# A change to a kernel

A Trainium2 kernel in raw Bass. Each change is traced through the code before it is run; then its result is given, and at the end why.

## The inputs

From the reference program:

~~~python
kernel_name = 'mk_sandwich_d1_jaxref_r4_f4a655'
~~~

The reference program's inputs, by name, type and shape:

~~~text
L0_attn_x: float32 [4, 1024, 256]
L0_attn_norm_w: float32 [256]
L0_attn_in_proj_w: float32 [256, 1024]
L0_attn_conv_w: float32 [512, 1, 4]
L0_attn_dt_w: float32 [512, 512]
L0_attn_dt_b: float32 [512]
L0_attn_A_log: float32 [512, 16]
L0_attn_B_w: float32 [512, 16]
L0_attn_C_w: float32 [512, 16]
L0_attn_D_skip: float32 [512]
L0_attn_out_proj_w: float32 [512, 256]
L0_ffn_gate_w: float32 [256, 8]
L0_ffn_Wg: float32 [8, 256, 704]
L0_ffn_Wu: float32 [8, 256, 704]
L0_ffn_Wd: float32 [8, 704, 256]
L0_ffn_Sg: float32 [256, 352]
L0_ffn_Su: float32 [256, 352]
L0_ffn_Sd: float32 [352, 256]
~~~

## The kernel

This version passes the check below. Parts that the changes do not touch are left out, as marked.

~~~python
from contextlib import ExitStack
import concourse.bass as bass
from concourse import mybir
F32 = mybir.dt.float32
I32 = mybir.dt.int32
U32 = mybir.dt.uint32
ALU = mybir.AluOpType
ACT = mybir.ActivationFunctionType
AX = mybir.AxisListType
P = 128
DM = 256
DI = 512
NS = 16
TAPS = 4
E = 8
TOPK = 2
FI = 704
SI = 352
NTOK = 4096
CH = 512
NCH = NTOK // CH
J = CH // P
KD = DM // P
ND = DI // P
# ... lines 25 to 30 stand in the diff
FIT = [(t * P, min(P, FI - t * P)) for t in range((FI + P - 1) // P)]
NSI = len(SIT)
# ... lines 33 to 46 left out
    for loop in range(-2, NCH + 2):
# ... lines 48 to 52 left out
def build(nc, x, norm_w, in_proj_w, conv_w, dt_w, dt_b, A_log, B_w, C_w, D_skip, out_proj_w,
          gate_w, Wg, Wu, Wd, Sg, Su, Sd, out):
# ... lines 55 to 64 stand in the diff
        def sbp(name, shape, dt=F32):
# ... lines 66 to 84 stand in the diff
        def bank(name):
            return ctx.enter_context(nc.psum_tensor(name, [P, 512], F32))
# ... lines 87 to 89 left out
        w_out = sb("w_out", [P, ND, DM])
# ... lines 91 to 107 left out
        st = sb("st", [P, J, 6])
        mv = sb("mv", [P, J, 2])
        va = sb("va", [P, J])
        r0 = sb("r0", [P, J])
        tn = sb("tn", [P, J])
# ... lines 113 to 123 left out
        bb = sb("bb", [P, NB, CH])
        hh = sb("hh", [P, 2, ND, CH])
        hl = sb("hl", [P, NS, ND])
        hs = sb("hs", [P, 2, CH])
        yT = [sb(f"yT{i}", [P, J, DI]) for i in range(2)]
        xr = sb("xr", [P, J, DM])
        st2 = sb("st2", [P, J, 6])
        mv2 = sb("mv2", [P, J, 2])
        va2 = sb("va2", [P, J])
        r2 = sb("r2", [P, J])
# ... lines 134 to 140 stand in the diff
        ix = sb("ix", [P, J, E], U32)
        ixf = sb("ixf", [P, J, TOPK])
        oh = sb("oh", [P, TOPK, J, E])
        mm_ = sb("mm_", [P, J + 1, E])
# ... lines 145 to 151 stand in the diff
        posl = sb("posl", [P, J, TOPK], U32)
        sgs = sb("sgs", [P, NSI, CH])
        sh = on
        cnt = sb("cnt", [P, E])
        cnti = sb("cnti", [P, E], I32)
        nti = sb("nti", [P, E], I32)
# ... lines 158 to 175 stand in the diff
        A = [bank(f"A{i}") for i in range(NQ)]
        full = [sem(f"full{i}") for i in range(NQ)]
        free = [sem(f"free{i}") for i in range(NQ)]
        s_w = sem("s_w"); s_w2 = sem("s_w2"); s_c = sem("s_c"); s_id = sem("s_id"); s_cst = sem("s_cst"); s_an = sem("s_an")
        s_x = sem("s_x"); s_p0v = sem("s_p0v"); s_p0r = sem("s_p0r"); s_p0n = sem("s_p0n"); s_xn = sem("s_xn")
        s_ln = sem("s_ln"); s_sil = sem("s_sil"); s_ssil = sem("s_ssil"); s_dt = sem("s_dt"); s_u = sem("s_u")
        s_bb = sem("s_bb"); s_bs = sem("s_bs"); s_bl = [sem(f"s_bl{i}") for i in range(NR)]; s_a = sem("s_a"); s_scan = sem("s_scan")
        s_ht = sem("s_ht"); s_y = sem("s_y"); s_hl = sem("s_hl")
        s_xr = sem("s_xr"); s_o1 = sem("s_o1"); s_o2 = sem("s_o2"); s_o3 = sem("s_o3"); s_x1 = sem("s_x1")
        s_l1 = sem("s_l1"); s_l2 = sem("s_l2"); s_l3 = sem("s_l3"); s_xf = sem("s_xf"); s_x1s = sem("s_x1s")
        s_hd = sem("s_hd"); s_ex = sem("s_ex"); s_ln0 = sem("s_ln0"); s_ln1 = sem("s_ln1"); s_ln2 = sem("s_ln2")
# ... lines 187 to 193 stand in the diff
            return full[PLACE[name, c][0]]
        def freesem(name, c):
# ... lines 196 to 206 left out
        def summed(e, m):
            if m % J:
                e.wait_ge(s_y, (J - 1) * (m // J) + m % J)
            else:
# ... lines 211 to 229 stand in the diff
                    e.wait_ge(s_xn, J * c)
                e.dma_start(xp[:], rows_of(x_rows, c)).then_inc(s_x, 16)
        def sp_proj(e, k, c):
            if k == 37:
                emptied(e, "bT", c)
                e.dma_start(b_d[c * NS:(c + 1) * NS, :], bT[0:NS, :]).then_inc(s_bs, 16)
        def sp_post(e, k, c):
            if k == 1:
                e.dma_start(xr[:], rows_of(x_rows, c)).then_inc(s_xr, 16)
            if k == 35:
                e.wait_ge(s_x1, c + 1)
                e.dma_start(rows_of(x1_d, c), xr[:]).then_inc(s_x1s, 16)
            if k == SLOTS - 1:
                e.wait_ge(s_xf, J * (c + 1))
                e.wait_ge(s_x1s, 16 * (c + 1))
        def sp_row(e, c, n):
# ... lines 246 to 250 left out
            e.dma_start(br[:, n % NR, :], b_d[c * NS + n:c * NS + n + 1, :].broadcast_to([P, CH])).then_inc(s_bl[n % NR], 16)
        def sp_main(e, c, k):
            if k % ND == 0:
                n = k // ND + AHEAD_ROW // ND
                if n < NS:
# ... lines 256 to 261 stand in the diff
            e.dma_start(w_gt[:], gate_w.rearrange("(k p) n -> p k n", p=P)).then_inc(s_w2, 16)
            e.dma_start(w_sg[:], Sg.rearrange("(k p) n -> p k n", p=P)).then_inc(s_w2, 16)
            e.dma_start(w_su[:], Su.rearrange("(k p) n -> p k n", p=P)).then_inc(s_w2, 16)
            for t, (i0, n) in enumerate(SIT):
                e.dma_start(w_sd[0:n, t, :], Sd[i0:i0 + n, :]).then_inc(s_w2, 16)
# ... lines 267 to 488 left out
        def act_post(e, k, c):
# ... lines 490 to 495 left out
            if k == 25:
                e.wait_ge(s_o1, c + 1)
                e.activation(r2[:], va2[:], ACT.Ln).then_inc(s_ln1, 1)
                e.wait_ge(s_ln1, c + 1)
                e.activation(r2[:], r2[:], ACT.Exp, scale=-0.5).then_inc(s_o2, 1)
            if k == 32:
                e.wait_ge(s_o3, c + 1)
                for j in range(J):
                    i = e.activation(on[:, j, :], on[:, j, :], ACT.Identity, scale=r2[:, j:j + 1], bias=nmr2[:, j:j + 1])
                i.then_inc(s_on, 1)
            if k == 39:
                e.wait_ge(s_l1, c + 1)
                e.activation(r2[:], va2[:], ACT.Ln).then_inc(s_ln2, 1)
                e.wait_ge(s_ln2, c + 1)
                e.activation(r2[:], r2[:], ACT.Exp, scale=-0.5).then_inc(s_l2, 1)
            if k == 45:
                if c:
# ... lines 513 to 519 stand in the diff
                    e.copy(xfT[:, h, :], at(f"xfT{h}", c)[:]).then_inc(freesem(f"xfT{h}", c), 1)
            if k == 58:
                e.wait_ge(s_m, c + 1)
                e.activation(e2[:], dif[:], ACT.Exp).then_inc(s_e2, 1)
# ... lines 524 to 590 left out
        def dve_post(e, k, c):
# ... lines 592 to 635 left out
            if k == 56:
                e.wait_ge(s_cr, 4 * c + 3)
                for kk in range(TOPK):
                    i = e.tensor_tensor(oh[:, kk, :, :], iota_e[:].unsqueeze(1).broadcast_to([P, J, E]),
                                        ixf[:, :, kk:kk + 1].broadcast_to([P, J, E]), ALU.is_equal)
                i.then_inc(s_cr, 1)
            if k == 59:
                filled(e, "rank", c)
                e.tensor_tensor(pos8[:], at("rank", c)[:, 0:J * E].rearrange("p (j e) -> p j e", e=E),
                                base[:].unsqueeze(1).broadcast_to([P, J, E]), ALU.add).then_inc(s_cp, 1)
            if k == 60:
                e.wait_ge(s_cp, 3 * c + 1)
                e.tensor_tensor(base[:], base[:], at("rank", c)[:, J * E:(J + 1) * E], ALU.add).then_inc(freesem("rank", c), 1)
            if k == 62:
# ... lines 650 to 656 stand in the diff
            for t, (i0, n) in enumerate(SIT):
                if k == (60, 61, SLOTS + 1)[t]:
                    e.wait_ge(s_ssil, NSI * c + t + 1)
                    filled(e, f"su{t}", c)
                    e.tensor_tensor(sgs[0:n, t, :], sgs[0:n, t, :], at(f"su{t}", c)[0:n, :], ALU.mult).then_inc(freesem(f"su{t}", c), 1)
        def dve_scan(e, c, k):
# ... lines 663 to 673 left out
            e.tensor_tensor_scan(hh[:, n % 2, d, :], bA[g % NA][:], bb[:, k % NB, :], hl[:, n, d:d + 1] if c % 2 else 0.0,
                                 ALU.mult, ALU.add).then_inc(s_scan, 1)
        def dve_sum(e, c, k):
# ... lines 677 to 683 left out
            if n == 1:
                if d == 1:
                    emptied(e, "bc", c)
                e.tensor_scalar(yy[:, d, :], bH[g % NH][:], cm, None, ALU.mult).then_inc(s_y, 1)
            else:
                summed(e, g - 2 * ND)
                e.scalar_tensor_tensor(out=yy[:, d, :], in0=bH[g % NH][:], scalar=cm, in1=yy[:, d, :],
                                       op0=ALU.mult, op1=ALU.add).then_inc(s_y, 1)
        def table_ends(e):
# ... lines 693 to 695 left out
            e.tensor_copy(tif[:], tii[:]).then_inc(s_te, 1)
            e.wait_ge(s_te, 1)
            e.tensor_scalar(padf[:], base[:], iopf[:, 0:1], None, ALU.add)
            e.tensor_tensor(cnt[:], base[:], capf[:], ALU.subtract).then_inc(s_te, 1)
            e.wait_ge(s_te, 2)
            e.tensor_copy(padi[:], padf[:]).then_inc(s_pad, 1)
            e.tensor_scalar(cnti[:], cnt[:], float(P - 1), None, ALU.add).then_inc(s_te, 1)
            e.wait_ge(s_te, 3)
            e.tensor_single_scalar(nti[:], cnti[:], P.bit_length() - 1, ALU.arith_shift_right).then_inc(s_te, 1)
            e.wait_ge(s_te, 4)
# ... lines 706 to 734 stand in the diff
                if c:
                    e.wait_ge(s_xn, J * c)
                e.tensor_scalar(va[:], mv[:, :, 1], 1.0 + EPS_RMS, EPS_LN * EPS_RMS, ALU.mult, ALU.add).then_inc(s_p0v, 1)
            if k == 54:
                newton(e, s_p0r, s_nx, s_p0n, c, mv, va, r0, tn, nmr)
        def pool_proj(e, k, c):
            par = c % 2
            if k == 5:
                if c:
                    filled(e, "cv3", c - 1)
                if c % 2:
                    e.tensor_copy(xin[:, :, 0:TAPS - 1], xin[:, :, CH:CH + TAPS - 1]).then_inc(s_hd, 1)
                else:
                    e.memset(xin[:, :, 0:TAPS - 1], 0.0).then_inc(s_hd, 1)
            for m in range(ND):
                if k == (43, 47, 51, 56)[m]:
                    e.wait_ge(s_ln, ND * c + m + 1)
                    e.tensor_tensor(dt[par][:, m, :], dt[par][:, m, :], u[par][:, m, :], ALU.add).then_inc(s_dt, 1)
                if k == (44, 48, 52, 57)[m]:
                    e.wait_ge(s_dt, ND * c + m + 1)
                    emptied(e, f"cv{m}", c)
                    e.tensor_tensor(u[par][:, m, :], dt[par][:, m, :], xc[par][:, m, :], ALU.mult).then_inc(s_u, 1)
        def pool_post(e, k, c):
            if k == 24:
                e.wait_ge(s_co, 3 * c + 3)
                if c:
                    e.wait_ge(s_xf, J * c)
                e.tensor_scalar(va2[:], mv2[:, :, 1], 1.0, EPS_LN, ALU.mult, ALU.add).then_inc(s_o1, 1)
            if k == 28:
                newton(e, s_o2, s_no, s_o3, c, mv2, va2, r2, tn2, nmr2)
            if k == 37:
                e.wait_ge(s_cl, 2 * c + 2)
                e.tensor_scalar(va2[:], mv2[:, :, 1], 1.0, EPS_LN, ALU.mult, ALU.add).then_inc(s_l1, 1)
            if k == 41:
                newton(e, s_l2, s_nl, s_l3, c, mv2, va2, r2, tn2, nmr2)
            if k == 55:
# ... lines 771 to 776 stand in the diff
            if k == 61:
                e.wait_ge(s_e2, c + 1)
                e.tensor_scalar(e2p[:], e2[:], 1.0, None, ALU.add)
                e.wait_ge(s_cp, 3 * c + 1)
                for kk in range(TOPK):
                    i = e.tensor_tensor(prd[:, kk, :, :], oh[:, kk, :, :], pos8[:], ALU.mult)
                i.then_inc(s_cp, 1)
            if k == SLOTS:
                e.wait_ge(s_cp, 3 * c + 3)
# ... lines 786 to 795 stand in the diff
                e.tensor_tensor(xr[:].rearrange("p j d -> p (j d)"), xr[:].rearrange("p j d -> p (j d)"),
                                on[:].rearrange("p j d -> p (j d)"), ALU.add).then_inc(s_x1, 1)
            for j in range(J):
# ... lines 799 to 804 stand in the diff
        def pool_input(e, c, k):
# ... lines 806 to 813 left out
            e.tensor_tensor(bb[:, k % NB, :], u[c % 2][:, d, :], br[:, n % NR, :], ALU.mult).then_inc(s_bb, 1)
# ... lines 815 to 821 left out
        def pool_last(e, c, n):
            e.wait_ge(s_scan, c * SLOTS + n * ND + ND)
            e.tensor_copy(hl[:, n, :], hh[:, n % 2, :, CH - 1]).then_inc(s_hl, 1)
        block = ctx.enter_context(nc.Block())
        @block.sync
        def _(e):
# ... lines 828 to 834 left out
            e.dma_start(dskip[:], D_skip.rearrange("(k p) -> p k", p=P), allow_slow_non_contiguous=True).then_inc(s_w, 16)
# ... lines 836 to 841 stand in the diff
                for k in range(SLOTS):
# ... lines 843 to 848 left out
                    if loop + 2 < NCH:
# ... lines 850 to 855 stand in the diff
            e.memset(below[:], 1.0).then_inc(s_c, 1)
            e.memset(ones[:], 1.0).then_inc(s_c, 1)
            e.memset(zro[:], 0.0).then_inc(s_c, 1)
            e.memset(one8[:], 1.0).then_inc(s_c, 1)
            e.memset(mm_[:, J, :], 0.0).then_inc(s_c, 1)
            e.iota(iota_i[:], [[1, E]], base=0, channel_multiplier=0).then_inc(s_c, 1)
            e.iota(capi[:], [[CAP, E]], base=0, channel_multiplier=0).then_inc(s_c, 1)
# ... lines 863 to 871 stand in the diff
                    for k in range(AHEAD_POOL):
# ... lines 873 to 886 left out
            e.wait_ge(s_pad, 1)
            for x_ in range(E):
                e.indirect_dma_start(out=xs_d, out_offset=bass.IndirectOffsetOnAxis(ap=padi[:, x_:x_ + 1], axis=0),
                                     in_=zro[:], in_offset=None).then_inc(s_padd, 16)
# ... lines 891 to 893 left out
        def _(e):
# ... lines 895 to 900 left out
            for loop in range(-2, NCH + 2):
# ... lines 902 to 904 left out
                for k in range(SLOTS):
# ... lines 906 to 916 left out
                    if loop + 2 < NCH:
# ... lines 918 to 924 stand in the diff
                    if 0 <= loop < NCH or loop == NCH and k < ND:
# ... lines 926 to 935 left out
                    if loop + 2 < NCH:
                        pe_lead(e, k, loop + 2)
        @block.vector
        def _(e):
            e.wait_ge(s_c, 10)
            e.wait_ge(s_w, 16 * 8)
            for k in range(KD):
                i = e.tensor_scalar(w_in[:, k, :], w_in[:, k, :], w_nm[:, k:k + 1], None, ALU.mult)
# ... lines 944 to 950 stand in the diff
            i.then_inc(s_cst, 1)
            e.wait_ge(s_cst, 4)
            for loop in range(-2, NCH + 2):
                for k in range(SLOTS):
# ... lines 955 to 966 left out
                    if loop == NCH + 1 and k == 4:
# ... lines 968 to 974 stand in the diff
        def bank(name):
# ... lines 976 to 1017 stand in the diff
            for f in range(2):
                for k in range(KD):
                    i = e.matmul(banks[f][:, 0:FH], xtT[:, t % 2, k, :], w[:, bass.ds(ex * (KD * FI) + (k * FI + f * FH), FH)],
# ... lines 1021 to 1033 left out
        def pe_turn_h(e, t):
# ... lines 1035 to 1038 left out
            for q, (i0, n) in enumerate(FIT):
                b, o = (bHA, q) if q < NB4 else (bHB, q - NB4)
# ... lines 1041 to 1051 stand in the diff
            e.wait_ge(s_kb, t + 1)
            if t:
                e.wait_ge(s_yt, t)
            else:
                e.wait_ge(s_zr, 2)
            for q in range(NF):
# ... lines 1058 to 1145 stand in the diff
            n = NF - 1
            for x_ in range(E):
                o = x_ * KD * FI
                e.dma_start(w_g[:, o:o + KD * FI].rearrange("p (k n) -> p k n", k=KD), Wg[x_].rearrange("(k p) n -> p k n", p=P)).then_inc(s_wt, 16)
                e.dma_start(w_u[:, o:o + KD * FI].rearrange("p (k n) -> p k n", k=KD), Wu[x_].rearrange("(k p) n -> p k n", p=P)).then_inc(s_wt, 16)
                o = x_ * NF * DM
# ... lines 1152 to 1183 stand in the diff
            ex = None
            for t in range(NT + 1):
                last = ex
                if t < NT:
# ... lines 1188 to 1202 left out
        def _(e):
            for t in range(-1, NT + 1):
# ... lines 1205 to 1211 left out
                if t >= 1:
                    e.wait_ge(s_th, t)
                    if t >= 3:
                        e.wait_ge(s_dn, t - 2)
                    e.copy(hT[:, (t - 1) % 2, 0:NB4, :].rearrange("p k q -> p (k q)"), bHA[:]).then_inc(s_ka, 1)
                if t + 1 < NT:
                    e.wait_ge(s_tx, t + 2)
                    if t + 1 >= 2:
# ... lines 1220 to 1237 stand in the diff
                        e.wait_ge(s_dn, t - 2)
                    for q in range(NB4, NF):
# ... lines 1240 to 1242 left out
                if t < NT:
# ... lines 1244 to 1247 left out
                    for f in range(2):
                        i = e.tensor_tensor(hm[:, t % 2, f * FH:(f + 1) * FH], sgm[:, t % 2, f * FH:(f + 1) * FH], bU[f][:, 0:FH], ALU.mult)
                    i.then_inc(s_h, 1)
                if t:
# ... lines 1252 to 1260 stand in the diff
def kernel(**inputs):
    import numpy as _np
# ... lines 1263 to 1275 left out
~~~

## The check

Each version is built for the chip and then run in the instruction-level simulator with its race detector on. The run must end, and the outputs must be finite and agree with the reference within bounds. A version can fail by a data race, a semaphore race, a deadlock, NaN or inf, wrong values, a read of memory that it has not written, or a refusal by the build. The simulator fills memory that was never written with NaN and refuses most reads of bytes that still belong to an earlier tile.

## Change 1, to the kernel above

~~~diff
--- before.py
+++ after.py
@@ -25,6 +25,9 @@
 SLOTS = NS * ND
 CAP = NTOK + P
 NT = NTOK * TOPK // P + E - 1
+RW = DM + 8
+TOK, P1, P2, I1 = DM, DM + 1, DM + 2, DM + 3
+SPARE = E * CAP
 EPS_LN = 1e-5
 EPS_RMS = 1e-6
 SIT = [(t * P, min(P, SI - t * P)) for t in range((SI + P - 1) // P)]
@@ -55,10 +58,9 @@
     x_rows = x.rearrange("b t d -> (b t) d")
     out_rows = out.rearrange("b t d -> (b t) d")
     x1_d = nc.dram_tensor("x1_scratch", (NTOK, DM), F32).ap()
-    sh_d = nc.dram_tensor("shared_scratch", (NTOK, DM), F32).ap()
-    xs_d = nc.dram_tensor("expert_in_scratch", (E * CAP, DM), F32).ap()
+    sh_d = nc.dram_tensor("sum_scratch", (NTOK + P, DM), F32).ap()
+    xs_d = nc.dram_tensor("expert_in_scratch", (SPARE + E * P, RW), F32).ap()
     b_d = nc.dram_tensor("b_scratch", (NCH * NS, CH), F32).ap()
-    ys_d = nc.dram_tensor("expert_out_scratch", (NT * P, DM), F32).ap()
     with ExitStack() as top:
         def sem(name):
             return top.enter_context(nc.semaphore(name))
@@ -66,19 +68,28 @@
             return top.enter_context(nc.sbuf_tensor(name, shape, dt))
         ident = sbp("ident", [P, P])
         base = sbp("base", [P, E])
-        posi = sbp("posi", [P, NTOK // P, TOPK], U32)
-        posa = sbp("posa", [P, NTOK // P, TOPK])
-        expa = sbp("expa", [P, NTOK // P, TOPK])
-        gat = sbp("gat", [P, NTOK // P, TOPK])
         padi = sbp("padi", [P, E], U32)
         iota_e = sbp("iota_e", [P, E])
-        off = sbp("off", [P, E])
+        te = sbp("te", [P, NT + 1])
         tab = sbp("tab", [1, 2, NT + 1], I32)
         phase1(nc, sem, x_rows, norm_w, in_proj_w, conv_w, dt_w, dt_b, A_log, B_w, C_w, D_skip,
-               out_proj_w, gate_w, Sg, Su, Sd, b_d, x1_d, sh_d, xs_d, ident, base, posa, expa, gat, padi, iota_e, off, tab)
-        phase2(nc, sem, Wg, Wu, Wd, x1_d, sh_d, xs_d, ys_d, out_rows, ident, iota_e, off, posa, expa, posi, gat, tab)
+               out_proj_w, gate_w, Sg, Su, Sd, b_d, x1_d, sh_d, xs_d, ident, base, padi, iota_e, te, tab)
+        phase2(nc, sem, Wg, Wu, Wd, x1_d, sh_d, xs_d, out_rows, ident, te, tab)
+def newton(e, s_in, s_chain, s_out, c, m, v, r, t, nm):
+    n = 4 * c
+    e.wait_ge(s_in, c + 1)
+    e.tensor_scalar(nm[:], m[:, :, 0], -1.0, None, ALU.mult)
+    e.tensor_tensor(t[:], r[:], r[:], ALU.mult).then_inc(s_chain, 1)
+    e.wait_ge(s_chain, n + 1)
+    e.tensor_tensor(t[:], t[:], v[:], ALU.mult).then_inc(s_chain, 1)
+    e.wait_ge(s_chain, n + 2)
+    e.tensor_scalar(t[:], t[:], -0.5, 1.5, ALU.mult, ALU.add).then_inc(s_chain, 1)
+    e.wait_ge(s_chain, n + 3)
+    e.tensor_tensor(r[:], r[:], t[:], ALU.mult).then_inc(s_chain, 1)
+    e.wait_ge(s_chain, n + 4)
+    e.tensor_tensor(nm[:], nm[:], r[:], ALU.mult).then_inc(s_out, 1)
 def phase1(nc, sem, x_rows, norm_w, in_proj_w, conv_w, dt_w, dt_b, A_log, B_w, C_w, D_skip,
-           out_proj_w, gate_w, Sg, Su, Sd, b_d, x1_d, sh_d, xs_d, ident, base, posa, expa, gat, padi, iota_e, off, tab):
+           out_proj_w, gate_w, Sg, Su, Sd, b_d, x1_d, sh_d, xs_d, ident, base, padi, iota_e, te, tab):
     with ExitStack() as ctx:
         def sb(name, shape, dt=F32):
             return ctx.enter_context(nc.sbuf_tensor(name, shape, dt))
@@ -134,7 +145,7 @@
         tn2 = sb("tn2", [P, J])
         nmr2 = sb("nmr2", [P, J])
         on = sb("on", [P, J, DM])
-        xf = sb("xf", [P, J, DM])
+        xf = sb("xf", [P, J, RW])
         xfT = sb("xfT", [P, KD, CH])
         lg = sb("lg", [P, J, E])
         mx = sb("mx", [P, J, E])
@@ -145,7 +156,6 @@
         dif = sb("dif", [P, J])
         e2 = sb("e2", [P, J])
         e2p = sb("e2p", [P, J])
-        p1 = sb("p1", [P, J])
         pos8 = sb("pos8", [P, J, E])
         prd = sb("prd", [P, TOPK, J, E])
         posf = sb("posf", [P, J, TOPK])
@@ -158,18 +168,17 @@
         ntf = sb("ntf", [P, E])
         one8 = sb("one8", [P, E])
         cum = sb("cum", [P, E])
-        tot = sb("tot", [1, 1])
         capf = sb("capf", [P, E])
-        tii = sb("tii", [1, NT + 1], I32)
-        tif = sb("tif", [1, NT + 1])
-        ge = sb("ge", [1, NT + 1, E - 1])
-        gn = sb("gn", [1, NT + 1, E - 1])
-        te = sb("te", [1, NT + 1])
+        tii = sb("tii", [P, NT + 1], I32)
+        tif = sb("tif", [P, NT + 1])
+        ge = sb("ge", [P, NT + 1, E])
+        gn = sb("gn", [1, NT + 1, E])
+        tr = sb("tr", [1, NT + 1])
         tp = sb("tp", [1, NT + 1])
         iop = sb("iop", [P, 1], I32)
         iopf = sb("iopf", [P, 1])
         padf = sb("padf", [P, E])
-        zro = sb("zro", [P, DM])
+        zro = sb("zro", [P, RW])
         bA = [bank(f"bA{i}") for i in range(NA)]
         bH = [bank(f"bH{i}") for i in range(NH)]
         bY = bank("bY")
@@ -187,7 +196,7 @@
         s_cx = sem("s_cx"); s_nx = sem("s_nx"); s_co = sem("s_co"); s_no = sem("s_no"); s_cl = sem("s_cl"); s_nl = sem("s_nl")
         s_cr = sem("s_cr"); s_cp = sem("s_cp"); s_te = sem("s_te"); s_on = sem("s_on"); s_rt = sem("s_rt"); s_hs = sem("s_hs"); s_ya = sem("s_ya"); s_y0 = sem("s_y0")
         s_m = sem("s_m"); s_e2 = sem("s_e2"); s_pos = sem("s_pos"); s_sc = sem("s_sc"); s_shs = sem("s_shs")
-        s_pad = sem("s_pad"); s_padd = sem("s_padd")
+        s_pad = sem("s_pad"); s_padd = sem("s_padd"); s_z = sem("s_z"); s_tk = sem("s_tk")
         def at(name, c):
             return A[PLACE[name, c][0]]
         def fullsem(name, c):
@@ -211,19 +220,6 @@
                 e.wait_ge(s_hs, m // J + 1)
         def rows_of(d, c):
             return d[c * CH:(c + 1) * CH, :].rearrange("(j p) d -> p j d", p=P)
-        def newton(e, s_in, s_chain, s_out, c, m, v, r, t, nm):
-            n = 4 * c
-            e.wait_ge(s_in, c + 1)
-            e.tensor_scalar(nm[:], m[:, :, 0], -1.0, None, ALU.mult)
-            e.tensor_tensor(t[:], r[:], r[:], ALU.mult).then_inc(s_chain, 1)
-            e.wait_ge(s_chain, n + 1)
-            e.tensor_tensor(t[:], t[:], v[:], ALU.mult).then_inc(s_chain, 1)
-            e.wait_ge(s_chain, n + 2)
-            e.tensor_scalar(t[:], t[:], -0.5, 1.5, ALU.mult, ALU.add).then_inc(s_chain, 1)
-            e.wait_ge(s_chain, n + 3)
-            e.tensor_tensor(r[:], r[:], t[:], ALU.mult).then_inc(s_chain, 1)
-            e.wait_ge(s_chain, n + 4)
-            e.tensor_tensor(nm[:], nm[:], r[:], ALU.mult).then_inc(s_out, 1)
         def sp_lead(e, k, c):
             if k == 44:
                 if c:
@@ -256,6 +252,11 @@
                     sp_row(e, c, n)
                 elif c + 1 < NCH:
                     sp_row(e, c + 1, n - NS)
+        def spare_rows(e):
+            e.wait_ge(s_id, 3)
+            e.dma_start(sh_d[NTOK:NTOK + P, :], zro[:, 0:DM]).then_inc(s_z, 16)
+            for x_ in range(E):
+                e.dma_start(xs_d[SPARE + x_ * P:SPARE + (x_ + 1) * P, :], zro[:]).then_inc(s_z, 16)
         def late_weights(e):
             e.dma_start(w_dt[:], dt_w.rearrange("(k p) n -> p k n", p=P)).then_inc(s_w2, 16)
             e.dma_start(w_out[:], out_proj_w.rearrange("(k p) n -> p k n", p=P)).then_inc(s_w2, 16)
@@ -513,7 +514,7 @@
                     e.wait_ge(s_sc, 16 * J * TOPK * c)
                 e.wait_ge(s_l3, c + 1)
                 for j in range(J):
-                    e.activation(xf[:, j, :], xr[:, j, :], ACT.Identity, scale=r2[:, j:j + 1], bias=nmr2[:, j:j + 1]).then_inc(s_xf, 1)
+                    e.activation(xf[:, j, 0:DM], xr[:, j, :], ACT.Identity, scale=r2[:, j:j + 1], bias=nmr2[:, j:j + 1]).then_inc(s_xf, 1)
             for h in range(KD):
                 if k == 48 + h:
                     filled(e, f"xfT{h}", c)
@@ -650,7 +651,7 @@
                 e.wait_ge(s_cp, 3 * c + 2)
                 if c:
                     e.wait_ge(s_rt, c)
-                e.reciprocal(p1[:], e2p[:])
+                e.reciprocal(xf[:, :, P1], e2p[:])
                 for kk in range(TOPK):
                     i = e.tensor_reduce(posf[:, :, kk], prd[:, kk, :, :], AX.X, ALU.add)
                 i.then_inc(s_cp, 1)
@@ -706,29 +707,22 @@
             e.tensor_copy(ntf[:], nti[:]).then_inc(s_te, 1)
             e.wait_ge(s_te, 5)
             e.tensor_tensor_scan(cum[:], one8[:], ntf[:], 0.0, ALU.mult, ALU.add).then_inc(s_te, 1)
+        def table_tiles(e):
+            each = [P, NT + 1, E]
             e.wait_ge(s_te, 6)
-            e.tensor_scalar(tot[:], cum[0:1, E - 1:E], -1.0, None, ALU.add)
-            e.tensor_tensor(off[:], cum[:], ntf[:], ALU.subtract).then_inc(s_te, 1)
+            e.tensor_tensor(ge[:], tif[:].unsqueeze(2).broadcast_to(each), cum[:].unsqueeze(1).broadcast_to(each), ALU.is_ge).then_inc(s_te, 1)
+            each = [1, NT + 1, E]
             e.wait_ge(s_te, 7)
-            e.tensor_scalar(tif[:], tif[:], tot[:, 0:1], None, ALU.min)
-            e.tensor_scalar(off[:], off[:], float(P), None, ALU.mult).then_inc(s_te, 1)
+            e.tensor_reduce(te[:], ge[:], AX.X, ALU.add)
+            e.tensor_tensor(gn[:], ge[0:1], ntf[0:1].unsqueeze(1).broadcast_to(each), ALU.mult).then_inc(s_te, 1)
             e.wait_ge(s_te, 8)
-            e.tensor_tensor(off[:], off[:], capf[:], ALU.subtract).then_inc(s_te, 1)
-        def table_tiles(e):
-            each = [1, NT + 1, E - 1]
+            e.tensor_scalar(tab[:, 0, :], te[0:1], float(E - 1), None, ALU.min)
+            e.tensor_scalar(tr[:], te[0:1], float(CAP), None, ALU.mult)
+            e.tensor_reduce(tp[:], gn[:], AX.X, ALU.add).then_inc(s_te, 1)
             e.wait_ge(s_te, 9)
-            e.tensor_tensor(ge[:], tif[:].unsqueeze(2).broadcast_to(each), cum[0:1, 0:E - 1].unsqueeze(1).broadcast_to(each), ALU.is_ge).then_inc(s_te, 1)
+            e.tensor_tensor(tp[:], tif[0:1], tp[:], ALU.subtract).then_inc(s_te, 1)
             e.wait_ge(s_te, 10)
-            e.tensor_reduce(te[:], ge[:], AX.X, ALU.add)
-            e.tensor_tensor(gn[:], ge[:], ntf[0:1, 0:E - 1].unsqueeze(1).broadcast_to(each), ALU.mult).then_inc(s_te, 1)
-            e.wait_ge(s_te, 11)
-            e.tensor_copy(tab[:, 0, :], te[:])
-            e.tensor_reduce(tp[:], gn[:], AX.X, ALU.add).then_inc(s_te, 1)
-            e.wait_ge(s_te, 12)
-            e.tensor_scalar(te[:], te[:], float(CAP), None, ALU.mult)
-            e.tensor_tensor(tp[:], tif[:], tp[:], ALU.subtract).then_inc(s_te, 1)
-            e.wait_ge(s_te, 13)
-            e.scalar_tensor_tensor(out=tab[:, 1, :], in0=tp[:], scalar=float(P), in1=te[:], op0=ALU.mult, op1=ALU.add)
+            e.scalar_tensor_tensor(out=tab[:, 1, :], in0=tp[:], scalar=float(P), in1=tr[:], op0=ALU.mult, op1=ALU.add)
         def pool_lead(e, k, c):
             if k == 50:
                 e.wait_ge(s_cx, 2 * c + 2)
@@ -771,6 +765,9 @@
                 e.wait_ge(s_cr, 4 * c + 2)
                 e.tensor_tensor(dif[:], mx[:, :, 1], mx[:, :, 0], ALU.subtract)
                 e.tensor_copy(ixf[:], ix[:, :, 0:TOPK]).then_inc(s_cr, 1)
+            if k == 50:
+                e.wait_ge(s_xf, J * (c + 1))
+                e.iota(xf[:].bitcast(I32)[:, :, TOK], [[P, J]], base=c * CH, channel_multiplier=1).then_inc(s_tk, 1)
             if k == 57:
                 e.wait_ge(s_cr, 4 * c + 4)
                 e.tensor_tensor(mm_[:, 0:J, :], oh[:, 0, :, :], oh[:, 1, :, :], ALU.add).then_inc(s_m, 1)
@@ -786,10 +783,8 @@
                 if c:
                     e.wait_ge(s_sc, 16 * J * TOPK * c)
                 e.tensor_copy(posl[:], posf[:]).then_inc(s_pos, 1)
-                e.tensor_copy(gat[:, c * J:(c + 1) * J, 0], p1[:])
-                e.tensor_tensor(gat[:, c * J:(c + 1) * J, 1], e2[:], p1[:], ALU.mult)
-                e.tensor_copy(posa[:, c * J:(c + 1) * J, :], posf[:])
-                e.tensor_copy(expa[:, c * J:(c + 1) * J, :], ixf[:]).then_inc(s_rt, 1)
+                e.tensor_tensor(xf[:, :, P2], e2[:], xf[:, :, P1], ALU.mult)
+                e.tensor_copy(xf[:, :, I1], ixf[:, :, 0]).then_inc(s_rt, 1)
             if k == 33:
                 e.wait_ge(s_on, c + 1)
                 e.wait_ge(s_xr, 16 * (c + 1))
@@ -799,6 +794,8 @@
                 if k == SLOTS + 2 + 2 * j:
                     e.wait_ge(s_pos, c + 1)
                     e.wait_ge(s_xf, J * (c + 1))
+                    e.wait_ge(s_rt, c + 1)
+                    e.wait_ge(s_tk, c + 1)
                     for kk in range(TOPK):
                         e.indirect_dma_start(out=xs_d, out_offset=bass.IndirectOffsetOnAxis(ap=posl[:, j, kk:kk + 1], axis=0),
                                              in_=xf[:, j, :], in_offset=None).then_inc(s_sc, 16)
@@ -836,6 +833,8 @@
             for loop in range(-2, NCH + 2):
                 if loop == -1:
                     late_weights(e)
+                if loop == 2:
+                    spare_rows(e)
                 if loop == 0:
                     for n in range(AHEAD_ROW // ND):
                         sp_row(e, 0, n)
@@ -850,6 +849,7 @@
                         sp_lead(e, k, loop + 2)
             e.wait_ge(s_x1s, 16 * NCH)
             e.wait_ge(s_shs, 16 * NCH)
+            e.wait_ge(s_z, 16 * (E + 1))
         @block.gpsimd
         def _(e):
             e.memset(ident[:], 0.0).then_inc(s_c, 1)
@@ -863,9 +863,10 @@
             e.iota(iop[:], [[0, 1]], base=0, channel_multiplier=1).then_inc(s_c, 1)
             e.iota(tii[:], [[1, NT + 1]], base=0, channel_multiplier=0).then_inc(s_c, 1)
             e.wait_ge(s_c, 10)
+            e.iota(zro[:].bitcast(I32)[:, TOK:TOK + 1], [[0, 1]], base=NTOK, channel_multiplier=1).then_inc(s_id, 1)
             e.affine_select(out=ident[:], in_=ident[:], compare_op=ALU.not_equal, fill=1.0, base=0, pattern=[[-1, P]], channel_multiplier=1).then_inc(s_id, 1)
             e.affine_select(out=below[:], in_=below[:], compare_op=ALU.is_gt, fill=0.0, base=0, pattern=[[1, P]], channel_multiplier=-1).then_inc(s_id, 1)
-            e.wait_ge(s_id, 2)
+            e.wait_ge(s_id, 3)
             e.wait_ge(s_cst, 4)
             for loop in range(-2, NCH + 2):
                 if loop == 0:
@@ -918,7 +919,7 @@
                         act_lead(e, k, loop + 2)
         @block.tensor
         def _(e):
-            e.wait_ge(s_id, 2)
+            e.wait_ge(s_id, 3)
             e.wait_ge(s_cst, 4)
             for loop in range(-2, NCH + 2):
                 for k in range(SLOTS):
@@ -944,7 +945,7 @@
             i.then_inc(s_cst, 1)
             e.tensor_copy(iota_e[:], iota_i[:]).then_inc(s_cst, 1)
             e.tensor_copy(base[:], capi[:]).then_inc(s_cst, 1)
-            e.wait_ge(s_id, 2)
+            e.wait_ge(s_id, 3)
             for d in range(ND):
                 for k in range(TAPS):
                     i = e.tensor_scalar(w_tap[:, d, k, :], ident[:], w_cv[:, d, k:k + 1], None, ALU.mult)
@@ -968,7 +969,7 @@
                         table_ends(e)
                     if loop == NCH + 1 and k == 5:
                         table_tiles(e)
-def phase2(nc, sem, Wg, Wu, Wd, x1_d, sh_d, xs_d, ys_d, out_rows, ident, iota_e, off, posa, expa, posi, gat, tab):
+def phase2(nc, sem, Wg, Wu, Wd, x1_d, sh_d, xs_d, out_rows, ident, te, tab):
     with ExitStack() as ctx:
         def sb(name, shape, dt=F32):
             return ctx.enter_context(nc.sbuf_tensor(name, shape, dt))
@@ -976,42 +977,37 @@
             return ctx.enter_context(nc.psum_tensor(name, [P, 512], F32))
         NF = len(FIT)
         NB4 = 4
-        UT = 2
+        NX = 4
+        UT = 4
         NU = NTOK // P // UT
-        R = 4
         w_g = sb("w_g", [P, E * KD * FI])
         w_u = sb("w_u", [P, E * KD * FI])
         w_d = sb("w_d", [P, E * NF * DM])
-        xt = sb("xt", [P, 2, DM])
+        xt = sb("xt", [P, NX, RW])
         xtT = sb("xtT", [P, 2, KD, P])
         sgm = sb("sgm", [P, 2, FI])
         hm = sb("hm", [P, 2, FI])
         hT = sb("hT", [P, 2, NF, P])
         yt = sb("yt", [P, 2, DM])
+        gt = sb("gt", [P, 2])
+        x1s = sb("x1s", [P, NU, UT, DM])
         bX = bank("bX"); bG = [bank("bG0"), bank("bG1")]; bU = [bank("bU0"), bank("bU1")]
         bHA = bank("bHA"); bHB = bank("bHB"); bD = bank("bD")
         s_wt = sem("s_wt")
-        s_in = [sem("s_in0"), sem("s_in1")]
+        s_in = [sem(f"s_in{i}") for i in range(NX)]
         s_tx = sem("s_tx"); s_kx = sem("s_kx"); s_g = sem("s_g"); s_gu = sem("s_gu"); s_si = sem("s_si"); s_h = sem("s_h")
         s_th = sem("s_th"); s_ka = sem("s_ka"); s_kb = sem("s_kb"); s_dn = sem("s_dn"); s_yt = sem("s_yt"); s_ys = sem("s_ys")
-        gidx = sb("gidx", [P, R, UT, TOPK], U32)
-        gwt = sb("gwt", [P, R, UT, TOPK])
-        yg = sb("yg", [P, R, TOPK, UT, DM])
-        x1u = sb("x1u", [P, R, UT, DM])
-        shu = sb("shu", [P, R, UT, DM])
-        ou = sb("ou", [P, R, UT, DM])
+        acc = w_g[:, 0:NU * UT * DM].rearrange("p (u j d) -> p u j d", u=NU, j=UT)
         st = sb("st3", [P, UT, 6])
-        mv = sb("mv3", [P, R, UT, 2])
-        va = sb("va3", [P, R, UT])
-        rr = sb("rr3", [P, R, UT])
+        mv = sb("mv3", [P, NU, UT, 2])
+        va = sb("va3", [P, NU, UT])
+        rr = sb("rr3", [P, NU, UT])
         tn = sb("tn3", [P, UT])
-        nm = sb("nm3", [P, R, UT])
-        adj = sb("adj", [P, NTOK // P * TOPK])
-        s_zr = sem("s_zr"); s_gi = sem("s_gi"); s_rows = sem("s_rows"); s_or = sem("s_or"); s_fl = sem("s_fl")
-        s_yg = [sem(f"s_yg{b}") for b in range(R)]
-        s_xu = [sem(f"s_xu{b}") for b in range(R)]
-        s_out = [sem(f"s_out{b}") for b in range(R)]
-        s_f1 = sem("s_f1"); s_f2 = sem("s_f2"); s_f3 = sem("s_f3"); s_f4 = sem("s_f4"); s_f5 = sem("s_f5")
+        nm = sb("nm3", [P, NU, UT])
+        s_zr = sem("s_zr"); s_gm = sem("s_gm"); s_gt = sem("s_gt")
+        s_x1u = sem("s_x1u"); s_acc = [sem(f"s_acc{u}") for u in range(NU)]; s_out = sem("s_out")
+        s_st = sem("s_st"); s_va = sem("s_va"); s_rl = sem("s_rl"); s_rr = sem("s_rr"); s_nn = sem("s_nn"); s_nm = sem("s_nm")
+        s_no3 = sem("s_no3"); s_o = sem("s_o")
         def pe_expert(e, t):
             return e.value_load(tab[0:1, 0, t:t + 1], min_val=0, max_val=E - 1)
         def pe_inner(e, ex, t, w, banks, s_):
@@ -1041,11 +1037,11 @@
                 i = e.transpose(b[0:n, o * P:(o + 1) * P], hm[:, t % 2, i0:i0 + n], ident[:])
             i.then_inc(s_th, 1)
         def pe_turn_in(e, t):
-            e.wait_ge(s_in[t % 2], 16 * (t // 2 + 1))
+            e.wait_ge(s_in[t % NX], 16 * (t // NX + 1))
             if t:
                 e.wait_ge(s_kx, t)
             for k in range(KD):
-                i = e.transpose(bX[:, k * P:(k + 1) * P], xt[:, t % 2, k * P:(k + 1) * P], ident[:])
+                i = e.transpose(bX[:, k * P:(k + 1) * P], xt[:, t % NX, k * P:(k + 1) * P], ident[:])
             i.then_inc(s_tx, 1)
         def pe_down(e, t, ex):
             e.wait_ge(s_ka, t + 1)
@@ -1058,88 +1054,48 @@
                 i = e.matmul(bD[:, 0:DM], hT[:, t % 2, q, :], w_d[:, bass.ds(ex * (NF * DM) + q * DM, DM)],
                              start=(q == 0), stop=(q == NF - 1))
             i.then_inc(s_dn, 1)
-        def pool_gather(e, t):
-            b = t % R
-            if t >= R:
-                e.wait_ge(s_f1, t - R + 1)
-            e.tensor_copy(gidx[:, b, :, :], posi[:, t * UT:(t + 1) * UT, :]).then_inc(s_gi, 1)
-            e.tensor_copy(gwt[:, b, :, :], gat[:, t * UT:(t + 1) * UT, :]).then_inc(s_gi, 1)
-            e.wait_ge(s_gi, 2 * t + 2)
-            for k in range(TOPK):
-                for q in range(UT):
-                    e.indirect_dma_start(out=yg[:, b, k, q, :], out_offset=None, in_=ys_d,
-                                         in_offset=bass.IndirectOffsetOnAxis(ap=gidx[:, b, q, k:k + 1], axis=0)).then_inc(s_yg[b], 16)
-        def unit_rows(d, t):
-            return d[t * UT * P:(t + 1) * UT * P, :].rearrange("(j p) d -> p j d", p=P)
-        def dve_unit(e, t):
-            b, b1 = t % R, (t - 1) % R
-            now, before = t < NU, 1 <= t <= NU
-            r = rr[:, b1, :]
-            if now:
-                e.wait_ge(s_xu[b], 32 * (t // R + 1))
-                e.wait_ge(s_gi, 2 * t + 2)
-                e.wait_ge(s_yg[b], 16 * UT * TOPK * (t // R + 1))
-                for q in range(UT):
-                    e.scalar_tensor_tensor(out=shu[:, b, q, :], in0=yg[:, b, 0, q, :], scalar=gwt[:, b, q, 0:1],
-                                           in1=shu[:, b, q, :], op0=ALU.mult, op1=ALU.add)
-                e.drain()
-                for q in range(UT):
-                    e.scalar_tensor_tensor(out=shu[:, b, q, :], in0=yg[:, b, 1, q, :], scalar=gwt[:, b, q, 1:2],
-                                           in1=shu[:, b, q, :], op0=ALU.mult, op1=ALU.add)
-            if before:
-                e.wait_ge(s_f2, t)
-                e.tensor_tensor(tn[:], r, r, ALU.mult)
-            e.drain()
-            if now:
-                for q in range(UT):
-                    e.bn_stats(st[:, q, :], shu[:, b, q, :])
-            if before:
-                e.tensor_tensor(tn[:], tn[:], va[:, b1, :], ALU.mult)
-            e.drain()
-            if now:
-                for q in range(UT):
-                    e.bn_aggr(mv[:, b, q, :], st[:, q, :])
-            if before:
-                e.tensor_scalar(tn[:], tn[:], -0.5, 1.5, ALU.mult, ALU.add)
-            e.drain()
-            if now:
-                e.tensor_scalar(va[:, b, :], mv[:, b, :, 1], EPS_LN, None, ALU.add).then_inc(s_f1, 1)
-            if before:
-                e.tensor_tensor(r, r, tn[:], ALU.mult)
-                e.drain()
-                e.scalar_tensor_tensor(out=nm[:, b1, :], in0=mv[:, b1, :, 0], scalar=-1.0, in1=r, op0=ALU.mult, op1=ALU.mult).then_inc(s_f3, 1)
+        def dve_gate(e, t):
+            x_ = xt[:, t % NX, :]
+            g = gt[:, t % 2:t % 2 + 1]
+            e.wait_ge(s_in[t % NX], 16 * (t // NX + 1))
             if t >= 2:
-                b2 = (t - 2) % R
-                e.wait_ge(s_f4, t - 1)
-                e.tensor_tensor(ou[:, b2, :, :].rearrange("p j d -> p (j d)"), x1u[:, b2, :, :].rearrange("p j d -> p (j d)"),
-                                ou[:, b2, :, :].rearrange("p j d -> p (j d)"), ALU.add).then_inc(s_f5, 1)
-        def act_root(e, t):
-            b = t % R
-            e.wait_ge(s_f1, t + 1)
-            e.activation(rr[:, b, :], va[:, b, :], ACT.Ln).then_inc(s_fl, 1)
-            e.wait_ge(s_fl, t + 1)
-            e.activation(rr[:, b, :], rr[:, b, :], ACT.Exp, scale=-0.5).then_inc(s_f2, 1)
-        def act_norm(e, t):
-            b = t % R
-            e.wait_ge(s_f3, t + 1)
-            if t >= R:
-                e.wait_ge(s_out[b], 16 * (t // R))
+                e.wait_ge(s_yt, t - 1)
+            e.tensor_scalar(g, x_[:, I1:I1 + 1], te[:, t:t + 1], x_[:, P1:P1 + 1], ALU.is_equal, ALU.mult).then_inc(s_gm, 1)
+            e.wait_ge(s_gm, t + 1)
+            e.tensor_tensor(g, g, x_[:, P2:P2 + 1], ALU.max).then_inc(s_gt, 1)
+        def unit_rows(d, u):
+            return d[u * UT * P:(u + 1) * UT * P, :].rearrange("(j p) d -> p j d", p=P)
+        def dve_stats(e, u):
+            e.wait_ge(s_acc[u], 16)
+            if u:
+                e.wait_ge(s_st, 2 * u)
             for q in range(UT):
-                i = e.activation(ou[:, b, q, :], shu[:, b, q, :], ACT.Identity, scale=rr[:, b, q:q + 1], bias=nm[:, b, q:q + 1])
-            i.then_inc(s_f4, 1)
-        def output_rows(e):
-            pa, ea = (t[:].rearrange("p t k -> p (t k)") for t in (posa, expa))
-            each = [P, NTOK // P * TOPK, E]
-            adj8 = yg[:, 0, 0, :, :].rearrange("p q (t e) -> p (q t) e", e=E)
-            e.tensor_tensor(adj8, ea.unsqueeze(2).broadcast_to(each), iota_e[:].unsqueeze(1).broadcast_to(each), ALU.is_equal).then_inc(s_or, 1)
-            e.wait_ge(s_or, 1)
-            e.tensor_tensor(adj8, adj8, off[:].unsqueeze(1).broadcast_to(each), ALU.mult).then_inc(s_or, 1)
-            e.wait_ge(s_or, 2)
-            e.tensor_reduce(adj[:], adj8, AX.X, ALU.add).then_inc(s_or, 1)
-            e.wait_ge(s_or, 3)
-            e.tensor_tensor(pa, pa, adj[:], ALU.add).then_inc(s_or, 1)
-            e.wait_ge(s_or, 4)
-            e.tensor_copy(posi[:].rearrange("p t k -> p (t k)"), pa).then_inc(s_rows, 1)
+                i = e.bn_stats(st[:, q, :], acc[:, u, q, :])
+            i.then_inc(s_st, 1)
+            e.wait_ge(s_st, 2 * u + 1)
+            for q in range(UT):
+                i = e.bn_aggr(mv[:, u, q, :], st[:, q, :])
+            i.then_inc(s_st, 1)
+        def dve_out(e, u):
+            e.wait_ge(s_x1u, 16 * NU)
+            for q in range(UT):
+                if q % 2 == 0:
+                    e.wait_ge(s_no3, UT * u + q + 2)
+                    e.tensor_tensor(x1s[:, u, q:q + 2, :].rearrange("p j d -> p (j d)"), x1s[:, u, q:q + 2, :].rearrange("p j d -> p (j d)"),
+                                    acc[:, u, q:q + 2, :].rearrange("p j d -> p (j d)"), ALU.add).then_inc(s_o, 1)
+        def pool_stats(e, u):
+            e.wait_ge(s_st, 2 * u + 2)
+            e.tensor_scalar(va[:, u, :], mv[:, u, :, 1], 1.0, EPS_LN, ALU.mult, ALU.add).then_inc(s_va, 1)
+            newton(e, s_rr, s_nn, s_nm, u, mv[:, u], va[:, u], rr[:, u], tn, nm[:, u])
+        def act_root(e, u):
+            e.wait_ge(s_va, u + 1)
+            e.activation(rr[:, u, :], va[:, u, :], ACT.Ln).then_inc(s_rl, 1)
+            e.wait_ge(s_rl, u + 1)
+            e.activation(rr[:, u, :], rr[:, u, :], ACT.Exp, scale=-0.5).then_inc(s_rr, 1)
+        def act_norm(e, u):
+            e.wait_ge(s_nm, u + 1)
+            for q in range(UT):
+                e.activation(acc[:, u, q, :], acc[:, u, q, :], ACT.Identity, scale=rr[:, u, q:q + 1], bias=nm[:, u, q:q + 1]).then_inc(s_no3, 1)
         block = ctx.enter_context(nc.Block())
         @block.sync
         def _(e):
@@ -1152,32 +1108,35 @@
                 e.dma_start(w_d[:, o:o + n * DM].rearrange("p (k n) -> p k n", k=n), Wd[x_][0:n * P, :].rearrange("(k p) n -> p k n", p=P)).then_inc(s_wt, 16)
                 e.dma_start(w_d[0:FI - n * P, o + n * DM:o + NF * DM], Wd[x_][n * P:FI, :]).then_inc(s_wt, 16)
                 e.wait_ge(s_wt, 64 * (x_ + 1))
-            for t in range(NU + R):
-                if t >= R:
-                    e.wait_ge(s_f5, t - R + 1)
-                    e.dma_start(unit_rows(out_rows, t - R), ou[:, t % R, :, :]).then_inc(s_out[t % R], 16)
-                if t < NU:
-                    e.dma_start(x1u[:, t % R, :, :], unit_rows(x1_d, t)).then_inc(s_xu[t % R], 16)
-                    e.dma_start(shu[:, t % R, :, :], unit_rows(sh_d, t)).then_inc(s_xu[t % R], 16)
-            for b in range(R):
-                e.wait_ge(s_out[b], 16 * NU // R)
+            for u in range(NU):
+                e.dma_start(x1s[:, u, :, :], unit_rows(x1_d, u)).then_inc(s_x1u, 16)
+            e.wait_ge(s_dn, NT)
+            e.wait_ge(s_ys, 16 * NT)
+            for u in range(NU):
+                e.dma_start(acc[:, u, :, :], unit_rows(sh_d, u)).then_inc(s_acc[u], 16)
+            for u in range(NU):
+                e.wait_ge(s_o, UT // 2 * (u + 1))
+                e.dma_start(unit_rows(out_rows, u), x1s[:, u, :, :]).then_inc(s_out, 16)
+            e.wait_ge(s_out, 16 * NU)
         @block.gpsimd
         def _(e):
             for t in range(-1, NT + 1):
                 if t + 1 < NT:
-                    if t + 1 >= 2:
-                        e.wait_ge(s_tx, t)
-                    row = e.value_load(tab[0:1, 1, t + 1:t + 2], min_val=0, max_val=E * CAP - P)
-                    e.dma_start(xt[:, (t + 1) % 2, :], xs_d[bass.ds(row, P), :]).then_inc(s_in[(t + 1) % 2], 16)
+                    if t + 1 >= NX:
+                        e.wait_ge(s_tx, t + 2 - NX)
+                        e.wait_ge(s_gt, t + 2 - NX)
+                        e.wait_ge(s_ys, 16 * (t + 2 - NX))
+                    row = e.value_load(tab[0:1, 1, t + 1:t + 2], min_val=0, max_val=SPARE + (E - 1) * P)
+                    e.dma_start(xt[:, (t + 1) % NX, :], xs_d[bass.ds(row, P), :]).then_inc(s_in[(t + 1) % NX], 16)
                 if t >= 1:
+                    e.wait_ge(s_in[(t - 1) % NX], 16 * ((t - 1) // NX + 1))
                     e.wait_ge(s_yt, t)
                     if t >= 2:
                         e.wait_ge(s_ys, 16 * (t - 1))
-                    e.dma_start(ys_d[(t - 1) * P:t * P, :], yt[:, (t - 1) % 2, :]).then_inc(s_ys, 16)
-            e.wait_ge(s_ys, 16 * NT)
-            e.wait_ge(s_rows, 1)
-            for t in range(NU):
-                pool_gather(e, t)
+                    e.indirect_dma_start(out=sh_d, out_offset=bass.IndirectOffsetOnAxis(ap=xt[:].bitcast(U32)[:, (t - 1) % NX, TOK:TOK + 1], axis=0),
+                                         in_=yt[:, (t - 1) % 2, :], in_offset=None, compute_op=ALU.add).then_inc(s_ys, 16)
+            for u in range(NU):
+                pool_stats(e, u)
         @block.tensor
         def _(e):
             pe_turn_in(e, 0)
@@ -1220,18 +1179,19 @@
                         e.wait_ge(s_gu, t)
                     e.copy(xtT[:, (t + 1) % 2, :, :].rearrange("p k q -> p (k q)"), bX[:, 0:KD * P]).then_inc(s_kx, 1)
             e.preload_act_table_set(LOGEXP)
-            for t in range(NU + 1):
-                if t < NU:
-                    act_root(e, t)
-                if t:
-                    act_norm(e, t - 1)
+            for u in range(NU + 1):
+                if u < NU:
+                    act_root(e, u)
+                if u:
+                    act_norm(e, u - 1)
         @block.vector
         def _(e):
             n = FIT[NF - 1][1]
             e.memset(hT[n:P, :, NF - 1, :], 0.0).then_inc(s_zr, 1)
             e.memset(w_d[n:P, :].rearrange("p (x k m) -> p x k m", x=E, k=NF)[:, :, NF - 1, :], 0.0).then_inc(s_zr, 1)
-            output_rows(e)
             for t in range(NT + 1):
+                if t < NT:
+                    dve_gate(e, t)
                 if t:
                     e.wait_ge(s_th, t)
                     if t >= 3:
@@ -1252,9 +1212,13 @@
                     e.wait_ge(s_dn, t)
                     if t >= 3:
                         e.wait_ge(s_ys, 16 * (t - 2))
-                    e.tensor_copy(yt[:, (t - 1) % 2, :], bD[:, 0:DM]).then_inc(s_yt, 1)
-            for t in range(NU + 2):
-                dve_unit(e, t)
+                    e.wait_ge(s_gt, t)
+                    e.tensor_scalar(yt[:, (t - 1) % 2, :], bD[:, 0:DM], gt[:, (t - 1) % 2:(t - 1) % 2 + 1], None, ALU.mult).then_inc(s_yt, 1)
+            for u in range(NU + 2):
+                if u < NU:
+                    dve_stats(e, u)
+                if u >= 2:
+                    dve_out(e, u - 2)
 _INS = ["L0_attn_x", "L0_attn_norm_w", "L0_attn_in_proj_w", "L0_attn_conv_w", "L0_attn_dt_w", "L0_attn_dt_b",
         "L0_attn_A_log", "L0_attn_B_w", "L0_attn_C_w", "L0_attn_D_skip", "L0_attn_out_proj_w",
         "L0_ffn_gate_w", "L0_ffn_Wg", "L0_ffn_Wu", "L0_ffn_Wd", "L0_ffn_Sg", "L0_ffn_Su", "L0_ffn_Sd"]
~~~

### Trace

1. Hunks in order.
- Constants: RW = 264, columns TOK/P1/P2/I1 = 256..259, SPARE = 8·4224 = 33792.
- DRAM: `sh_d` gains 128 rows; `xs_d` becomes (33792+1024, 264); `ys_d` goes.
- Persistent tiles: posi, posa, expa, gat, off go; `te` [P,72] comes. `newton` moves to module level.
- Phase 1: `xf` and `zro` widen, `p1` goes, table tiles reshaped; semaphores `s_z`, `s_tk`; `spare_rows`; P1/P2/I1/TOK written into `xf`; `s_id` target 3.
- `table_tiles` rewritten, `s_te` now up to 10.
- Phase 2: `xt` four deep, `dve_gate`, `gt`, accumulating scatter into `sh_d`, `acc` laid over `w_g`, `x1s`, new norm tail.

2. Space. Phase 2 bytes per partition:
- w_g and w_u 45056 each, w_d 49152, xt 4224, xtT 2048, sgm and hm 5632 each;
- hT 6144, yt 2048, gt 8, x1s 32768, small tiles 96+256+384+16, persistent tiles about 1472.

The sum is near 199992, against about 212992 usable. Phase 1 trades 1024+ bytes of removed persistent tiles for about the same in new ones. Room remains.

3. Tables. NT = 64+7 = 71. `ge` holds t >= cum[e] for all 8 experts, so `te` is the expert number, or 8 past the last tile. `tab[:,1]` = te·4224 + (t − sum of ntf)·128. For t past the total this is 33792 + (t−total)·128. The total is at least 64 and t at most 70, so at most six tiles past SPARE, inside the eight that `spare_rows` writes. `max_val=SPARE + (E - 1) * P` plus 128 rows ends exactly at the tensor's end. The expert number is clamped by `float(E - 1), None, ALU.min`. The `s_te` increments run 6 (cum), 7 (ge), 8 (gn, after te), 9 (tp), 10 (subtract), and the waits match.

4. `zro`: memset, then `wait_ge(s_c, 10)`, then the iota into TOK. SP waits `s_id` 3, which needs all three Pool increments. Pad rows therefore carry token 4096+p, P1 = P2 = 0, I1 = 0. DVE, PE and Pool waits all moved to 3. The SP wait `s_z` 16·9 matches one plus eight DMAs.

5. Could the spare writes from SP collide with Pool's scatters into `xs_d`? Nothing orders chunk 0's scatters against them, but `posl` addresses run below 33792 and spare rows start there. The bytes differ; only a detector that takes the whole tensor for an indirect write would object. The printed lines do not tell.

6. `xf` side columns against chunk c−1's scatters. ACT waits `s_sc` 16·8·c before it writes xf. Pool's iota at k=50 waits `s_xf` 4(c+1), hence follows those scatters. For c=1 that is s_sc 64, then s_xf 8. DVE's `e.reciprocal(xf[:, :, P1], e2p[:])` waits `s_cp` 3c+2, whose increment Pool makes at k=61, after its k=50 wait, so it too follows. P2 and I1 are written by Pool after `s_cp` 3c+3. The scatter waits `s_pos`, `s_xf`, `s_rt` and `s_tk` at c+1: every used column is covered. Token = c·512 + j·128 + p matches `rows_of`.

7. Does the k=50 wait close a cycle? ACT's k=45 needs `s_l3`, which Pool's k=41 supplies, and scatters that Pool issued at k≤8 of that loop. Both come before 50 on Pool's queue. No cycle shows.

8. Columns 260..263 of `xf` are written by no printed line, and the tile was fully written before the change, so no unseen line covers them. The scatter `in_=xf[:, j, :]` copies them to `xs_d`, and the load copies them to `xt`. Does any operand take them? PE transposes `xt[:, t % NX, k * P:(k + 1) * P]`, at most column 255; the gate takes 257..259; the offset takes 256. No arithmetic reads the NaN, and no output row includes it. Only a check on plain DMA sources would stop here. This remains the largest doubt.

9. Gate. `(I1 == te[t]) * P1`, then max with P2. e2 = exp(second − first) ≤ 1, so P1 ≥ P2: a first choice gives P1, a second choice gives P2. Pad rows and spare rows give 0. Both pointer scalars are fp32 [P,1], which the Trainium skill requires to share a dtype. `gt[t%2]` reuse waits `s_yt` t−1, that is tile t−2's multiply; the multiply waits `s_gt` t.

10. Pool loop by hand. t=−1, 0, 1, 2 load tiles 0..3 without the reuse waits. t=3 loads tile 4 into slot 0 after s_tx 1, s_gt 1, s_ys 16: tile 0 transposed, gated, scattered. Tile 0's scatter was issued at t=1, so no stall for ever. t=70 has no load and scatters tile 69; t=71 scatters tile 70 after s_ys 16·70. `yt` reuse at DVE t=3 waits s_ys 16, tile 0's scatter.

11. Accumulation. The Trainium skill says repeated indices in one accumulating scatter lose additions, and accumulates must wait for each other in full. Within one tile, tokens of one expert are distinct and pads 4096+p come from 128 consecutive rows. Between tiles, `e.wait_ge(s_ys, 16 * (t - 1))` waits for the full count. The phase's start finds `sh_d` finished through `s_shs` and `s_z`. Largest index 4223, 4224 rows.

12. Tail. `acc` needs 8192 of `w_g`'s 11264 elements; SP waits `s_dn` 71 and `s_ys` 16·71 first, so PE has finished w_g and all additions have landed. Chain for u=0: s_acc[0] 16, s_st 1 then 2, va → s_va 1, ACT root → s_rr 1, newton s_nn 1..4, s_nm 1, ACT norm s_no3 1..4, DVE add at 2 and 4, s_o 2, output. For u=1: s_st 2 guards `st`, newton starts at n=4. ACT root(1) precedes norm(0) and needs s_va 2, which Pool reaches after s_rr 1. DVE runs stats 0..2 before out 0, and besides DVE's own s_st these stats need only s_acc. The last out, u=7, waits s_no3 32 = 4·8. No cycle.

13. Operands: newton now gets access patterns such as `mv[:, u]` and slices them as before. GpSimd touches no PSUM; the scatter reads SBUF, accumulates on the Pool queue as required, and casts nothing.

14. Weighing. No ordering or value fault was found. The riskiest new access is the accumulating scatter, closed by the `s_ys` wait and distinct tokens. The unwritten pad columns travel only through DMAs and reach no arithmetic. A pass is forecast, with that copy and the spare-row writes as residual doubt.

Verdict before the run: it passes the check (chance of passing: 66 in 100).

### Result

The version read memory that it had not written, or went out of bounds.

~~~text
RuntimeError: Attempt to read data for sbuf tensor xf (id: 67) accessed memory that's partially uninitialized
~~~

## Trying a fix

Step 8 found this: the uninitialized part of `xf` in the message is columns 260..263, read by the scatter's `in_=xf[:, j, :]`. `RW = DM + 8` allots them although only four side columns exist. Here the row width is made equal to the written width, 260.

~~~diff
--- before.py
+++ after.py
@@ -26,5 +26,5 @@
 CAP = NTOK + P
 NT = NTOK * TOPK // P + E - 1
-RW = DM + 8
+RW = DM + 4
 TOK, P1, P2, I1 = DM, DM + 1, DM + 2, DM + 3
 SPARE = E * CAP
~~~

With `RW` 260, ACT writes columns 0..255 and TOK, P1, P2 and I1 fill 256..259, all awaited before the scatter. `xf`, `zro`, `xs_d` and `xt` shrink together, so row widths still agree and space falls; no semaphore count moves. The main risk is a second fault hidden by the early stop: the unordered spare-row writes into `xs_d`, or the accumulating tail, neither reached yet for certain. A pass is more likely than not. Chance of passing: 77 in 100.

The patched version passed the check.

The run confirms the narrower row in the simulator; the patched version was not run on a chip. The patch cures the fault: the rows that the scatter sends no longer contain words without a writer, and no wait or count moved. It gives up the four spare words per row. No other place needs mending, since `zro` is memset whole and each slot of `xt` is loaded whole before its use.

## Why change 1 failed

The check fails a read of memory that was not written, as its own statement says, and the source of a DMA counts as a read whether or not any result uses the bytes. Waits order writes that exist and cannot supply a missing one. Before the change `xf` was DM columns wide and the activation filled each row. The stray words were copied by DMAs but entered no arithmetic and no scatter offset, so they endangered no value.

The trace in hindsight. Step 8 found the exact place and then weighed it wrongly. Its question "Does any operand take them?" settles whether results are harmed, not whether the check passes. It named "a check on plain DMA sources" as what would stop the kernel, but kept that as a doubt, although the check lists a read of unwritten memory as a failure separate from NaN and wrong values. Comparing 264 columns read with 260 written decided the case before the run.

Step 6's "every used column is covered" counted the columns used later, not those that the scatter reads. Its figure for c=1 is also wrong: 16·J·TOPK·c is 128, not 64, though the ordering it argues does not depend on that.

Step 8's argument that nothing consumes the words holds, and step 2's 199992 bytes recounts correctly. On step 5's doubt, the patched version narrows the rows but leaves the row numbers and the order of the spare-row writes and the scatters as they were, and the detector did not object.

To carry over. When a change widens a row that a DMA moves whole, compare the columns the DMA reads with the columns that have a writer; in this check an unused padding word still counts as an unwritten read.
